# A change to a kernel

A Trainium2 kernel in Tile. Each change is traced through the code before it is run; then its result is given, and at the end why.

## The inputs

The reference program's inputs, by name, type and shape:

~~~text
x: float32 [4, 64, 128, 128]
L0_conv_fg_w1: float32 [16, 64]
L0_conv_fg_w2: float32 [64, 16]
L0_conv_q_w: float32 [64, 64]
L0_conv_q_b: float32 [64]
L0_conv_sr1_w: float32 [64, 64, 8, 8]
L0_conv_sr1_b: float32 [64]
L0_conv_ln1_g: float32 [64]
L0_conv_ln1_b: float32 [64]
L0_conv_kv1_w: float32 [64, 128]
L0_conv_kv1_b: float32 [128]
L0_conv_sr2_w: float32 [64, 64, 16, 16]
L0_conv_sr2_b: float32 [64]
L0_conv_ln2_g: float32 [64]
L0_conv_ln2_b: float32 [64]
L0_conv_kv2_w: float32 [64, 128]
L0_conv_kv2_b: float32 [128]
L0_conv_dw_w: float32 [64, 1, 3, 3]
L0_conv_proj_w: float32 [64, 64]
L0_conv_proj_b: float32 [64]
L1_conv_gn1_w: float32 [64]
L1_conv_gn1_b: float32 [64]
L1_conv_afno_w1: float32 [2, 4, 16, 16]
L1_conv_afno_b1: float32 [2, 4, 16]
L1_conv_afno_w2: float32 [2, 4, 16, 16]
L1_conv_afno_b2: float32 [2, 4, 16]
L1_conv_gn2_w: float32 [64]
L1_conv_gn2_b: float32 [64]
L1_conv_fe_w: float32 [64, 64]
L1_conv_fe_b: float32 [64]
L1_conv_g1_w: float32 [128, 64]
L1_conv_g1_b: float32 [128]
L1_conv_bn1_g: float32 [128]
L1_conv_bn1_b: float32 [128]
L1_conv_bn1_rm: float32 [128]
L1_conv_bn1_rv: float32 [128]
L1_conv_ca_w1: float32 [8, 128]
L1_conv_ca_b1: float32 [8]
L1_conv_ca_w2: float32 [128, 8]
L1_conv_ca_b2: float32 [128]
L1_conv_g2_w: float32 [64, 128]
L1_conv_g2_b: float32 [64]
L1_conv_bn2_g: float32 [64]
L1_conv_bn2_b: float32 [64]
L1_conv_bn2_rm: float32 [64]
L1_conv_bn2_rv: float32 [64]
L1_conv_g3_w: float32 [16, 64]
L1_conv_g3_b: float32 [16]
L1_conv_shared_w: float32 [2, 64, 64]
L1_conv_shared_b: float32 [2, 64]
L1_conv_expert_w: float32 [16, 64, 64]
L1_conv_expert_b: float32 [16, 64]
L2_conv_w1: float32 [64, 64, 20, 20]
L3_conv_spa_in_w: float32 [256, 64]
L3_conv_spa_conv_w: float32 [128, 1, 4]
L3_conv_spa_conv_b: float32 [128]
L3_conv_spa_xproj_w: float32 [36, 128]
L3_conv_spa_dt_w: float32 [128, 4]
L3_conv_spa_dt_b: float32 [128]
L3_conv_spa_A_log: float32 [128, 16]
L3_conv_spa_D: float32 [128]
L3_conv_spa_out_w: float32 [64, 128]
L3_conv_spe_in_w: float32 [32, 8]
L3_conv_spe_conv_w: float32 [16, 1, 4]
L3_conv_spe_conv_b: float32 [16]
L3_conv_spe_xproj_w: float32 [33, 16]
L3_conv_spe_dt_w: float32 [16, 1]
L3_conv_spe_dt_b: float32 [16]
L3_conv_spe_A_log: float32 [16, 16]
L3_conv_spe_D: float32 [16]
L3_conv_spe_out_w: float32 [8, 16]
L3_conv_spa_gn_w: float32 [64]
L3_conv_spa_gn_b: float32 [64]
L3_conv_spe_gn_w: float32 [64]
L3_conv_spe_gn_b: float32 [64]
L3_conv_att_w: float32 [2]
~~~

## The kernel

This version passes the check below. Parts that the changes do not touch are left out, as marked.

~~~python
from contextlib import ExitStack, contextmanager
import ml_dtypes
import numpy as np
import concourse.bass as bass
import concourse.tile as tile
from concourse import mybir
F32 = mybir.dt.float32
BF16 = mybir.dt.bfloat16
AF = mybir.ActivationFunctionType
ALU = mybir.AluOpType
AX = mybir.AxisListType
PSUM = bass.MemoryType.PSUM
DRAM = bass.MemoryType.DRAM
NB, C, N = 4, 64, 128
HW = N * N
NM = 20
KEYS = 320
NE, TOPK = 16, 4
NS = 16
KW = 65
ZC = 33
RUN = 60
CW = KW + 4
RZ = CW * N
CR = 7
# ... lines 26 to 29 left out
class Pack:
    def __init__(self):
        self.parts, self.at, self.n = [], {}, 0
    def add(self, name, a):
        a = np.asarray(a, np.float32)
        a = a.reshape(a.shape[0], -1) if a.ndim != 1 else a.reshape(-1, 1)
        self.at[name] = (a.shape[0], self.n, a.shape[1])
        self.parts.append(a)
        self.n += a.shape[1]
    def array(self):
        out = np.zeros((128, self.n), np.float32)
        for (rows, c0, w), a in zip(self.at.values(), self.parts):
            out[:rows, c0 : c0 + w] = a
        return out
def both(a):
    return np.concatenate([a, a], 0)
def blocks(a, n):
    out = np.zeros((n * a.shape[0], n * a.shape[1]), np.float32)
    for i in range(n):
        out[i * a.shape[0] : (i + 1) * a.shape[0], i * a.shape[1] : (i + 1) * a.shape[1]] = a
    return out
def spread(a, n):
    out = np.zeros((a.shape[0], n, a.shape[1], n), np.float32)
    for i in range(n):
        out[:, i, :, i] = a
    return out.reshape(a.shape[0] * n, a.shape[1] * n)
def head_cols(a):
    out = np.zeros(a.shape[:-1] + (4, 32), np.float32)
    out[..., :16] = a.reshape(a.shape[:-1] + (4, 16))
    return out.reshape(a.shape[:-1] + (128,))
def mode_order():
    out = []
    for t in range(4):
        one = [(2 * t + 1 + a, p) for a in range(2) for p in range(NM)]
        out.append(one + [((-q) % NM, (-p) % NM) for q, p in one] + [((0, 10, 9, 11)[t], p) for p in range(NM)])
    return out
def transform_tables():
    t = {}
    i = np.arange(N, dtype=np.float64)
    th = 2 * np.pi / N
    ang = lambda a, b: th * np.outer(a, b)
    ar, ai = np.arange(65), np.arange(1, 64)
    t["fh"] = np.concatenate([np.cos(ang(i, ar)), -np.sin(ang(i, ai))], 1)
# ... lines 73 to 81 stand in the diff
    t["hcos"], t["hsin"] = c32, s32
    by_32 = np.arange(N).reshape(2, 2, 32).transpose(1, 0, 2).reshape(N)
    t["zr"] = np.concatenate([c32.T, -s32.T], 0)[:, by_32]
    t["zi"] = np.concatenate([s32.T, c32.T], 0)[:, by_32]
    a32 = np.where(k32 == 0, 1.0, 2.0)[:, None] / N
    t["iw"] = np.concatenate([a32 * c32.T, -a32 * s32.T], 0)
    m = np.arange(NM)
    cm, sm = np.cos(ang(i, m)), np.sin(ang(i, m))
    t["wl2"] = np.concatenate([cm, sm], 1)
    f = th * (m[:, None] + m[None, :])
    al2, be2 = 1 - np.sin(f), np.cos(f)
    r1 = cm[:, None, :] * al2[None] - sm[:, None, :] * be2[None]
    r2 = -sm[:, None, :] * al2[None] - cm[:, None, :] * be2[None]
    neg = (-m) % NM
    for name, r in (("r1", r1), ("r2", r2)):
        t[name] = r
        t[name + "n"] = r[:, neg][:, :, neg]
    ker = np.exp(-0.5 * np.arange(-4, 5, dtype=np.float32) ** 2)
# ... lines 100 to 106 left out
    mask = (np.abs(np.fft.fftfreq(N)) <= 0.25).astype(np.float64)
    gs = blur(N)
    c1, s1 = np.cos(ang(i, m + 1)), np.sin(ang(i, m + 1))
    ht = [cm, -sm, -s1, -c1]
    wt = [cm, sm, c1, s1]
    g = np.stack([(gs @ a).T for a in ht], 1)
    wi = np.stack([((gs @ a) * mask[:, None]).T for a in wt], 0)
    t["gq"] = np.zeros((100, N, 32))
    t["wiq"] = np.zeros((4, 32, N))
    for quarter, rows in enumerate(mode_order()):
        for a in range(5):
            for i, (q, p) in enumerate(rows[20 * a : 20 * a + 20]):
                t["gq"][20 * a + i, :, a:20:5] = g[p].T
# ... lines 120 to 126 left out
    t["ident"] = np.eye(128)
    t["gm8"] = (c128[:, None] // 8 == c128[None] // 8) / 16.0
    last = CW * (N % CR)
# ... lines 130 to 134 left out
    share = np.where(np.arange(128) < 64, 1 - odd, odd)
    t["gme"] = np.stack([np.broadcast_to((c128[:, None] // 16 == b) * share[:, None] / 16.0, (128, 128)) for b in range(NB)], 1)
    t["goh"] = (c128[:, None] // 16 == np.arange(4)[None]).astype(np.float64)
    t["fold"] = (c128[:, None] == np.arange(C)[None]) / HW
    t["half"] = (c128[:, None] == np.arange(C)[None]) * 0.5
    p = np.arange(128)
    t["mine"] = p[:, None] // 64 + np.array([[0.0, 2.0]])
    e = np.arange(NE)
    t["lt"] = np.broadcast_to((e[None, :] < e[:, None]).reshape(1, -1), (128, NE * NE))
    t["sg"] = np.where((p[:, None] >= 64) & (p[None] < 64), -1.0, 1.0)
    i64 = np.eye(64)
    t["hsum"] = np.block([[i64, i64], [i64, -i64]])
    t["hneg"] = np.block([[-i64, i64], [i64, i64]])
    return t
def layouts(inp):
    tb = transform_tables()
    L0 = {k[8:]: np.asarray(v) for k, v in inp.items() if k.startswith("L0_conv_")}
    L1 = {k[8:]: np.asarray(v) for k, v in inp.items() if k.startswith("L1_conv_")}
# ... lines 153 to 162 stand in the diff
    a.add("projb", both(L0["proj_b"]))
    for i in ("1", "2"):
        a.add("kvk" + i, head_cols(L0[f"kv{i}_w"][:, :C]))
        a.add("kvv" + i, L0[f"kv{i}_w"][:, C:])
        kb = head_cols(L0[f"kv{i}_b"][:C]).reshape(4, 32).copy()
        kb[:, 16] = 4.0
        a.add("kb" + i, kb.reshape(128))
        a.add("vb" + i, L0[f"kv{i}_b"][C:])
        a.add("srb" + i, np.broadcast_to(L0[f"sr{i}_b"], (128, C)))
        a.add("lng" + i, L0[f"ln{i}_g"])
        a.add("lnb" + i, L0[f"ln{i}_b"])
    a.add("dw", L0["dw_w"].reshape(C, 9))
    sr1 = L0["sr1_w"].reshape(C, C, 8, 4, 2).transpose(4, 1, 2, 3, 0)
    out["sr1"] = np.ascontiguousarray(sr1.reshape(128, 32, C))
    sr2 = L0["sr2_w"].reshape(C, C, 16, 8, 2).transpose(4, 1, 2, 3, 0)
    out["sr2"] = np.ascontiguousarray(sr2.reshape(128, 128, C))
    for k in ("w1t", "hcos", "hsin", "zr", "zi", "iw", "gm8", "fold", "half", "mine", "lt", "sg", "wl2", "hsum", "hneg"):
        a.add(k, both(tb[k]) if k == "iw" else tb[k])
    for i in ("1", "2"):
        w, bb = L1["afno_w" + i], L1["afno_b" + i].reshape(2, C)
        wr, wi = (np.zeros((C, C), np.float32) for _ in range(2))
        for n in range(4):
            at = slice(16 * n, 16 * n + 16)
            wr[at, at], wi[at, at] = w[0, n], w[1, n]
        a.add("aw" + i, np.concatenate([np.concatenate([wr, wi], 1), np.concatenate([wi, wr], 1)], 0))
# ... lines 188 to 194 left out
    a.add("fe", blocks(L1["fe_w"].T, 2))
    a.add("sh", both(np.concatenate([L1["shared_w"][s].T for s in range(2)], 1)))
    a.add("shb", L1["shared_b"].reshape(128))
    a.add("ew", both(L1["expert_w"].transpose(2, 0, 1)))
    a.add("eb", both(L1["expert_b"].T))
    for k in ("g1_w", "ca_w1", "ca_w2", "g2_w", "g3_w"):
        a.add(k, L1[k].T)
# ... lines 202 to 207 left out
    for rows in mode_order():
        for q, p in rows[:40] + rows[80:]:
            mw.append(np.concatenate([w1[:, :, p, q], w1[:, :, (-p) % NM, (-q) % NM]], 0))
# ... lines 211 to 222 left out
    for name, n in (("spa", 1), ("spe", 8)):
        w = {k[4:]: v for k, v in L3.items() if k.startswith(name + "_")}
        di, r = w["dt_w"].shape
        rep = lambda v: np.repeat(v, n, axis=0)
        groups = lambda m: m if n == 1 else np.einsum("cd,gh->gcdh", m, eye).reshape(n * m.shape[0], n * m.shape[1])
        inw = w["in_w"].T
        d.add(name + "_in", both(groups(inw[:, :di])))
        d.add(name + "_z", both(groups(inw[:, di:])))
        cw = rep(w["conv_w"][:, 0]).T
        for j in range(2):
            rows = [np.broadcast_to(cw[2 * j + i], (64, 128)) for i in range(2)]
            d.add(f"{name}_c{j}", np.concatenate(rows, 0))
# ... lines 235 to 237 left out
        d.add(name + "_dt", spread(w["dt_w"].T, n))
# ... lines 239 to 241 left out
        al = rep(w["A_log"]).reshape(8, 16, 2, 8)
        d.add(name + "_al", al.transpose(1, 3, 0, 2).reshape(128, 16))
        d.add(name + "_d", rep(w["D"]))
        ow = w["out_w"].T
# ... lines 246 to 249 left out
    for k in ("gm16w", "gme", "goh", "ident"):
# ... lines 251 to 255 left out
class Net:
    def __init__(self, tc, aps, at, out):
        self.tc, self.nc, self.d, self.at, self.out = tc, tc.nc, aps, at, out
        self.turn = 0
        self.pair = False
    def ps(self, tag):
        if tag == "pt":
            self.pair = not self.pair
            tag = "s" if self.pair else "pt"
        if tag == "s":
            return self.ps_pair()[:, :512]
        return self.bank(tag)
    def ps_pair(self):
        return self.psum.tile([128, 1024], F32, tag="s", name="ps_s", bufs=self.psbufs["s"])
    def mm(self, out, lhsT, rhs, start=True, stop=True):
        self.nc.tensor.matmul(out, lhsT, rhs, start=start, stop=stop)
    def move(self, out, in_):
# ... lines 273 to 275 left out
        else:
            self.nc.scalar.copy(out, in_)
    def unpack(self, pool, which):
        name = "pack_" + which
        t = pool.tile(list(self.d[name].shape), F32, name=name)
# ... lines 281 to 285 left out
    def norm_affine(self, pool, mv, gm, w, b, eps, rows=128):
        nc = self.nc
        n = mv.shape[0]
# ... lines 289 to 299 left out
        nc.scalar.activation(sd, p2[:rows, 0:1], AF.Sqrt, bias=eps[:rows])
# ... lines 301 to 309 left out
    def layers_0_to_2(self, x2s, x2k):
        tc, nc = self.tc, self.nc
        with ExitStack() as ctx:
            const = ctx.enter_context(tc.tile_pool(name="const", bufs=1))
# ... lines 314 to 320 left out
            with tc.tile_pool(name="big", bufs=4) as big, tc.tile_pool(name="srw", bufs=1) as srw:
                self.big = big
# ... lines 323 to 325 left out
                for b in range(NB):
                    with self.banks(f"a{b}", s=2, pt=2, m=2):
                        xf = self.spectral_gate(b)
                        kT, va, hold = self.keys_values(b, xf)
                    with self.banks(f"b{b}", s=3, pt=3, o=1, m=1):
                        xc = self.attention(b, xf, kT, va)
                    hold.close()
                    with self.banks(f"c{b}", s=2, pt=2, m=2):
                        self.fourier_mixing(b, xc)
                        self.experts(b, xc)
                        self.hartley(b, xc)
            with self.banks("d", s=2, pt=2, m=2):
                self.hartley_back(x2s, x2k)
    @contextmanager
    def banks(self, name, **bufs):
        with self.tc.tile_pool(name="psum_" + name, bufs=1, space=PSUM) as self.psum:
            self.psbufs = bufs
            yield
    def bank(self, tag):
# ... lines 345 to 352 stand in the diff
            f"p ({' '.join(names)}) -> p {' '.join(names)}", **{n: s for n, s in zip(names[1:], shape[2:])}
        ) if len(shape) > 2 else t
    def spectral_gate(self, b):
        nc, k = self.nc, self.k
        xh = self.big_tile(128, C, N)
        src = self.d["x"][b].rearrange("c h w -> h c w")
        for i in range(2):
            nc.sync.dma_start(xh[:, 32 * i : 32 * i + 32, :], src[:, 32 * i : 32 * i + 32, :])
        A = self.big_tile(128, N, C)
        for c4 in range(0, C, 4):
            p = self.ps("pt")
# ... lines 364 to 450 stand in the diff
            p = self.ps("pt")
            for i in range(4):
                w = 2 * (w4 + i)
                self.mm(p[:, 128 * i : 128 * i + 128], Cw[:, w : w + 2, :].rearrange("s w c -> s (w c)"), k("ih"))
            src = p.rearrange("p (w a i) -> p i a w", w=4, a=8)
            for a in range(2):
                self.move(xf[:, 8 * a : 8 * a + 8, :, w4 : w4 + 4], src[:, 8 * a : 8 * a + 8])
        return xf
    def keys_values(self, b, xf):
        nc, k = self.nc, self.k
        xflat = xf.rearrange("p i a w -> p (i a w)")
        sr2 = self.big_tile(128, 128, C)
        nc.scalar.dma_start(sr2, self.d["sr2"])
        hold = ExitStack()
        kp = hold.enter_context(self.tc.tile_pool(name=f"kv{b}", bufs=1))
        xsT = kp.tile([64, KEYS], F32, name="xsT")
        def normed(p, rows, path, at):
            xs = kp.tile([128, C], F32, name="xs", bufs=2)[:rows]
            nc.vector.tensor_tensor(xs, p[:rows, :C], k("srb" + path)[:rows], ALU.add)
            st = kp.tile([128, 6], F32, name="lnst", bufs=2)[:rows]
            nc.vector.bn_stats(st, xs)
            mv = kp.tile([128, 2], F32, name="lnmv", bufs=2)[:rows]
            nc.vector.bn_aggr(mv, st)
            sd = kp.tile([128, 1], F32, name="lnsd", bufs=2)[:rows]
            nc.scalar.activation(sd, mv[:, 1:2], AF.Sqrt, bias=self.eps[:rows])
            nc.vector.reciprocal(sd, sd)
            nc.vector.tensor_scalar(xs, xs, mv[:, 0:1], sd, ALU.subtract, ALU.mult)
            pt = self.ps("m")
            nc.tensor.transpose(pt[:C, :rows], xs, k("ident")[:rows, :rows])
            nc.vector.tensor_scalar(
                xsT[:, at : at + rows], pt[:C, :rows], k("lng" + path), k("lnb" + path), ALU.mult, ALU.add
# ... lines 482 to 499 left out
        pk, pv = self.ps("s"), self.ps("pt")
        for i, (at, n) in enumerate(((0, 256), (256, 64))):
# ... lines 502 to 506 left out
        for par in range(2):
            src = pv[:64, 128 * par : 128 * par + 128].rearrange("p (a w) -> p a w", a=8)
            nc.vector.tensor_scalar(vp[0][:, 1 + par : 16 + par : 2, 1:17], src, k("vb1"), None, ALU.add)
        src = pv[:64, 256:320].rearrange("p (a w) -> p a w", a=8)
        nc.vector.tensor_scalar(vp[1][:, 1:9, 1:9], src, k("vb2"), None, ALU.add)
        for i, (v, par, step, wd, at) in enumerate(
            ((vp[0], 0, 2, 16, 0), (vp[0], 1, 2, 16, 128), (vp[1], 0, 1, 8, 256))
        ):
            o = vd[:, at : at + 8 * wd].rearrange("p (a w) -> p a w", a=8)
            for tap in range(9):
                dy, dx = divmod(tap, 3)
                win = v[:, dy + par : dy + par + 7 * step + 1 : step, dx : dx + wd]
# ... lines 519 to 524 left out
            pt = self.ps("m")
            self.mm(pt[:rows, :C], vd[:, at : at + rows], k("ident")[:C, :C])
            nc.vector.tensor_copy(va[:rows, i, :, 0:16], pt[:rows, :C].rearrange("p (h d) -> p h d", h=4))
        return kT, va, hold
    def attention(self, b, xf, kT, va):
        nc, k = self.nc, self.k
        xc = self.big_tile(128, 64, N)
# ... lines 532 to 534 left out
        ring = [self.big_tile(128, 16, 512) for _ in range(2)]
        with self.tc.tile_pool(name=f"at{b}", bufs=2) as ap:
            qs, us, os, ns = {}, {}, {}, {}
            def slot(n, i):
                return ring[n % 2][:, i, :]
            def queries(n):
                ps = []
                for m in (n, n + 1):
                    wp, i2 = m % 2, m // 2
                    half = slice(64 * wp, 64 * wp + 64)
                    ps.append(self.bank("om"[wp]))
                    self.mm(ps[-1], k("qw")[half], xflat[half, 512 * i2 : 512 * i2 + 512])
                for m, p in enumerate(ps):
                    qs[n + m] = ap.tile([128, 512], F32, name="qT", bufs=4)
                    nc.scalar.activation(qs[n + m], p, AF.Identity, bias=k("qb"))
            def maxima(n, j, pair):
                ps = []
                for h in (2 * pair, 2 * pair + 1):
                    hd = slice(32 * h, 32 * h + 32)
                    ps.append(self.bank("s"))
                    self.mm(ps[-1][:, :KEYS], qs[n][hd, 128 * j : 128 * j + 128], kT[hd, :KEYS])
                for i, p in enumerate(ps):
                    at = 64 * pair + 32 * i + 16
                    nc.vector.tensor_reduce(self.nmz[n % 2][:, j, at : at + 1], p[:, :KEYS], AX.X, ALU.max, negate=True)
            def lowered(n):
                p = self.ps("m")
                for j in range(4):
                    nc.tensor.transpose(p[:, 128 * j : 128 * j + 128], self.nmz[n % 2][:, j, :], k("ident"))
                us[n] = ap.tile([128, 512], F32, name="uT")
                nc.vector.tensor_tensor(us[n], p, qs.pop(n), ALU.add)
            def weights(n, i):
                kt, pair = divmod(i, 2)
                rows = slice(0, 128 if kt < 2 else 64)
                ps = []
                for h in (2 * pair, 2 * pair + 1):
                    hd = slice(32 * h, 32 * h + 32)
                    ps.append(self.bank("pt"))
                    self.mm(ps[-1], kT[hd, 128 * kt : 128 * kt + 128], us[n][hd, :])
                for q, p in enumerate(ps):
                    nc.scalar.activation(slot(n, 2 * i + q)[rows], p[rows], AF.Exp)
            def sums(n, kt):
                if kt == 0:
                    os[n] = self.bank("o")
                rows = slice(0, 128 if kt < 2 else 64)
                for h in range(4):
                    self.mm(
                        os[n][32 * h : 32 * h + 32, :],
                        va[rows, kt, h, :],
                        slot(n, 4 * kt + h)[rows],
# ... lines 584 to 586 left out
                if kt == 2:
                    del us[n]
                    o = ap.tile([128, 512], F32, name="o")
                    nc.scalar.copy(o, os.pop(n))
                    os[n] = o
            def divided(n):
                p = self.ps("m")
                o = os.pop(n)
                for j in range(4):
                    nc.tensor.transpose(p[:, 128 * j : 128 * j + 128], o[:, 128 * j : 128 * j + 128], k("ident"))
# ... lines 597 to 600 left out
                nc.vector.tensor_tensor(
                    ns[n], v[:, :, 0:16], r.unsqueeze(2).to_broadcast([128, 16, 16]), ALU.mult
                )
            def turned(n):
                p = self.ps("m")
                v = ns.pop(n).rearrange("p (j h) d -> p j (h d)", j=4)
                for j in range(4):
                    nc.tensor.transpose(p[:C, 128 * j : 128 * j + 128], v[:, j, :], k("ident"))
                ns[n] = ap.tile([C, 512], F32, name="nT")
                nc.scalar.copy(ns[n], p[:C])
# ... lines 611 to 621 left out
            for n in range(32):
                do = lambda when, f, *a, n=n: todo.append((6 * n + when, len(todo), f, (n, *a)))
# ... lines 624 to 631 left out
                for kt, when in enumerate((11.6, 14.6, 15.5)):
                    do(when, sums, kt)
                do(20.4, divided)
                do(25.4, turned)
                do(29.4, projected)
            E = mybir.EngineType
            with self.tc.manual_schedule(engines={E.PE, E.DVE, E.Activation}):
# ... lines 639 to 641 left out
    def turned(self, xc):
        T = self.big_tile(128, C, 2, 64)
        for h4 in range(0, 64, 4):
            p = self.ps("pt")
            for i in range(4):
                self.nc.tensor.transpose(p[:, 128 * i : 128 * i + 128], xc[:, h4 + i, :], self.k("ident"))
            self.move(
                T[:, :, :, h4 : h4 + 4].rearrange("w c a h -> w h a c"), p.rearrange("w (h a c) -> w h a c", h=4, a=2)
            )
        return T.rearrange("w c a h -> w c (a h)")
    def fourier_mixing(self, b, xc):
        nc, k = self.nc, self.k
        with self.tc.tile_pool(name=f"fm{b}", bufs=1) as fp, self.tc.tile_pool(name=f"fmw{b}", bufs=3) as fw:
            st = fp.tile([128, 16, 6], F32, name="st1")
            for i in range(16):
                nc.vector.bn_stats(st[:, i, :], xc[:, 4 * i : 4 * i + 4, :].rearrange("p h w -> p (h w)"))
            mv = fp.tile([128, 2], F32, name="mv1")
            nc.vector.bn_aggr(mv, st.rearrange("p i s -> p (i s)"))
            s1, t1 = self.norm_affine(fp, mv, k("gm8"), k("gn1_w"), k("gn1_b"), self.eps)
            T = self.turned(xc)
            U = self.big_tile(128, 32, 3, C)
            for c4 in range(0, C, 4):
                p = self.ps("pt")
                for i in range(4):
                    self.mm(p[:, 128 * i : 128 * i + 128], T[:, c4 + i, :], k("w1t", N))
                for t in range(3):
                    self.move(
                        U[:, :, t, c4 : c4 + 4].rearrange("h k c -> h c k"),
                        p.rearrange("h (c t k) -> h t c k", c=4, t=4)[:, t],
                    )
            X = fp.tile([128, 32, 32], F32, name="X")
            for k0 in (0, 16):
                p = self.ps("s")
                for t, tab in enumerate(("hcos", "hsin")):
                    for g in range(4):
                        at = slice(k0 + 4 * g, k0 + 4 * g + 4)
# ... lines 678 to 684 left out
                xk = fw.tile([128, 512], F32, name="xk", bufs=2)
                self.move(xk, p)
                p = self.ps("s")
                for i in range(4):
                    nc.tensor.transpose(p[:, 128 * i : 128 * i + 128], xk[:, 128 * i : 128 * i + 128], k("ident"))
# ... lines 690 to 698 left out
            aw = [fp.tile([128, 128], F32, name=f"aw{i}") for i in range(2)]
            for i in range(2):
                nc.gpsimd.tensor_tensor(aw[i], k(f"aw{i + 1}"), k("sg"), ALU.mult)
            o1 = fp.tile([128, 32, 32], F32, name="o1")
            for k0 in (0, 16):
                p = self.ps("s")
                self.mm(p, aw[0], X[:, k0 : k0 + 16, :].rearrange("p a b -> p (a b)"))
                nc.scalar.activation(
                    o1[:, k0 : k0 + 16, :].rearrange("p a b -> p (a b)"), p, AF.Gelu, bias=k("ab1")
                )
            o2 = fp.tile([64, 32, C], F32, name="o2")
            for k0 in range(0, 32, 8):
# ... lines 711 to 718 left out
                nc.vector.tensor_tensor(
                    o2[:, k0 : k0 + 8, :],
                    p[:64].rearrange("p (a c) -> p a c", a=8),
                    k("ab2").unsqueeze(1).to_broadcast([64, 8, C]),
                    ALU.add,
                )
            Z = self.big_tile(128, 32, 2, C)
            for c8 in range(0, C, 8):
                p = self.ps("pt")
                for i in range(8):
                    for h in range(2):
                        for r, tab in enumerate(("zr", "zi")):
# ... lines 731 to 736 left out
                src = p.rearrange("p (c a h) -> p a c h", c=8, a=2)
                for a in range(2):
                    self.move(Z[:, :, a, c8 : c8 + 8].rearrange("p h c -> p c h"), src[:, a])
            s1p = fp.tile([128, 1], F32, name="s1p")
            nc.vector.tensor_scalar(s1p, s1, 1.0, None, ALU.add)
            st2 = fp.tile([128, 16, 6], F32, name="st2")
            for i in range(8):
                ps = [self.ps("pt") for _ in range(2)]
                for j in range(4):
                    for h, p in enumerate(ps):
                        rows = slice(64 * h, 64 * h + 64)
# ... lines 748 to 752 left out
                for h, p in enumerate(ps):
                    h0 = 32 * h + 4 * i
                    at = xc[:, h0 : h0 + 4, :].rearrange("p h w -> p (h w)")
                    tmp = fw.tile([128, 512], F32, name="tmp")
                    nc.scalar.activation(tmp, at, AF.Identity, bias=t1, scale=s1p)
# ... lines 758 to 762 left out
    def gate_constants(self, const):
# ... lines 764 to 766 left out
        for i, (n, lin) in enumerate(((128, "g1_b"), (64, "g2_b"))):
            bn = f"bn{i + 1}_"
            sd = const.tile([n, 1], F32, name=bn + "sd")
            nc.scalar.activation(sd, k(bn + "rv"), AF.Sqrt, bias=self.eps[:n])
# ... lines 771 to 776 left out
            self.bn.append((s, t))
        self.wsel = [const.tile([128, 128], F32, name=f"wsel{i}") for i in range(2)]
    def experts(self, b, xc):
        nc, k = self.nc, self.k
        E = mybir.EngineType
        with self.tc.tile_pool(name=f"ex{b}", bufs=1) as ep, self.tc.tile_pool(name=f"exw{b}", bufs=3) as ew:
            feats = self.big_tile(128, 8192)
            ysh = [self.big_tile(128, 8, 1024) for _ in range(2)]
            gs = ep.tile([128, 16], F32, name="gs")
            px = lambda i: slice(512 * i, 512 * i + 512)
            piece = lambda i: xc[:, 4 * i : 4 * i + 4, :].rearrange("p h w -> p (h w)")
            acc = lambda i: ysh[i // 8][:, i % 8, :]
            def features(i):
                hn = ew.tile([128, 512], F32, name="hn")
                nc.vector.tensor_scalar(hn, piece(i), self.s2, self.t2, ALU.mult, ALU.add)
                p = self.bank("pt")
                self.mm(p, k("fe"), hn)
                nc.scalar.activation(feats[:, px(i)], p, AF.Gelu, bias=k("fe_b"), accum_out=gs[:, i : i + 1])
            def pair(i, w, bias, out):
                p = self.ps_pair()
                for a in range(2):
                    half = slice(64 * a, 64 * a + 64)
                    self.mm(p[:, 512 * a : 512 * a + 512], w[half], feats[half, px(i)])
                nc.scalar.activation(out, p, AF.Gelu, bias=bias)
            def shared(i):
                pair(i, k("sh"), k("shb"), acc(i))
            def column(lhsT, rhs, n):
                p = self.bank("m")
# ... lines 805 to 808 left out
            def chosen(i, p):
                y = ew.tile([128, 1024], F32, name="y")
                pair(i, self.wsel[p], eb[:, p : p + 1], y)
                nc.vector.scalar_tensor_tensor(acc(i), y, gate[:, p : p + 1], acc(i), ALU.mult, ALU.add)
            def added(i):
                p = self.bank("pt")
# ... lines 815 to 817 left out
            gf, h1, a1, sg, h2 = (tile_(n, m) for n, m in ((64, "gf"), (128, "h1"), (8, "a1"), (128, "sgm"), (64, "h2")))
            with self.tc.manual_schedule(engines={E.PE, E.DVE, E.Activation}):
# ... lines 820 to 826 left out
                nc.scalar.activation(h1, column(k("g1_w"), gf, 128), AF.Gelu, bias=self.bn[0][1], scale=self.bn[0][0])
                shared(2)
                nc.scalar.activation(a1, column(k("ca_w1"), h1, 8), AF.Gelu, bias=k("ca_b1"))
                shared(3)
                nc.scalar.activation(sg, column(k("ca_w2"), a1, 128), AF.Tanh, bias=k("ca_b2"))
                nc.vector.tensor_scalar(sg, sg, 0.5, 0.5, ALU.mult, ALU.add)
                nc.vector.tensor_tensor(h1, h1, sg, ALU.mult)
                shared(4)
                nc.scalar.activation(h2, column(k("g2_w"), h1, 64), AF.Gelu, bias=self.bn[1][1], scale=self.bn[1][0])
                shared(5)
                p = self.bank("m")
# ... lines 838 to 840 left out
                sj = sc.unsqueeze(1).to_broadcast([128, NE, NE])
                se = sc.unsqueeze(2).to_broadcast([128, NE, NE])
                gt, eq = (ep.tile([128, NE, NE], F32, name=m) for m in ("gtj", "eqj"))
                nc.vector.tensor_tensor(gt, sj, se, ALU.is_gt)
                nc.vector.tensor_tensor(eq, sj, se, ALU.is_equal)
                nc.vector.tensor_tensor(eq, eq, k("lt").rearrange("p (e j) -> p e j", e=NE), ALU.mult)
                nc.vector.tensor_tensor(gt, gt, eq, ALU.add)
                rank = tile_(128, "rank", NE)
                nc.vector.tensor_reduce(rank, gt, AX.X, ALU.add)
# ... lines 850 to 858 left out
                def select(i):
                    wt = ew.tile([128, C, NE], F32, name="wt", bufs=2)
                    nc.gpsimd.tensor_tensor(wt, wall, oh[:, i, :].unsqueeze(1).to_broadcast([128, C, NE]), ALU.mult)
                    at = slice(64 * (i % 2), 64 * (i % 2) + 64)
                    nc.vector.tensor_reduce(self.wsel[i // 2][:, at], wt, AX.X, ALU.add)
                def picked(name, src, n, by):
                    t = ep.tile([128, n, NE], F32, name=name + "t")
                    nc.vector.tensor_tensor(t, by, src.unsqueeze(1).to_broadcast([128, n, NE]), ALU.mult)
# ... lines 867 to 875 left out
                nc.scalar.activation(gate, gate, AF.Exp, scale=0.5)
                nc.scalar.activation(val, val, AF.Exp, scale=0.5)
# ... lines 878 to 892 left out
    def hartley(self, b, xc):
        nc, k = self.nc, self.k
        T = self.turned(xc)
        U = self.big_tile(128, 2 * NM, C)
        for c4 in range(0, C, 4):
            p = self.ps("pt")
# ... lines 899 to 904 left out
        with self.tc.tile_pool(name=f"ht{b}", bufs=1) as hp:
# ... lines 906 to 920 left out
    def hartley_back(self, x2s, x2k):
        tc, nc = self.tc, self.nc
        with tc.tile_pool(name="hb", bufs=1) as hp:
# ... lines 924 to 927 left out
            with tc.tile_pool(name="hw", bufs=4) as wp:
                for t, rows in enumerate(mode_order()):
# ... lines 930 to 941 left out
                    pairs = p[:64, :320].rearrange("o (i s b) -> o s b i", s=2, b=NB)
# ... lines 943 to 949 left out
            with tc.tile_pool(name="hs", bufs=3) as sp:
# ... lines 951 to 958 left out
                def over_q(h4):
                    dt = dts.pop(h4)
                    for bp in range(2):
                        if h4 % 8 == 0:
                            rows[bp] = (
                                sp.tile([128, 8, CW], F32, name=f"st{bp}"),
                                sp.tile([128, 8, KW], F32, name=f"sk{bp}"),
# ... lines 966 to 977 left out
                        if h4 % 8 == 4:
                            h0 = h4 - 4
# ... lines 980 to 986 left out
    def layer3(self, x2s, x2k, y1, ye):
        tc, nc = self.tc, self.nc
        self.x2s, self.x2k, self.y1, self.ye = x2s, x2k, y1, ye
        with ExitStack() as ctx:
            pool = lambda name, bufs: ctx.enter_context(tc.tile_pool(name=name, bufs=bufs))
            const = pool("c3", 1)
            self.psum = ctx.enter_context(tc.tile_pool(name="psum3", bufs=1, space=PSUM))
# ... lines 994 to 997 left out
            with tc.tile_pool(name="d3", bufs=1) as dp:
# ... lines 999 to 1020 left out
    def scan_constants(self, pool, k):
# ... lines 1022 to 1040 left out
        one = keep("one", (128, 1))
# ... lines 1042 to 1053 left out
            nc.vector.tensor_scalar(keep(key, (128, 128)), k("ident"), by, None, ALU.mult)
# ... lines 1055 to 1058 left out
    def spa_load(self, u):
        nc, n = self.nc, u["n"]
        A = self.work.tile([128, CR * CW + 2], F32, name="A0", bufs=3)
# ... lines 1062 to 1078 left out
    def spe_load(self, m, g):
        n = min(4 * CPX, GPX - 4 * CPX * m)
        A = self.A1[m % 2]
        b, half = divmod(g, 2)
        at = half * GPX + 4 * CPX * m
        src = self.image(self.x2k, b)[:, at : at + n].rearrange("(t c) x -> c t x", c=8)
        self.nc.sync.dma_start(A[8 * g : 8 * g + 8, 3:10, :n], src[:, 0:7])
        self.nc.sync.dma_start(A[64 + 8 * g : 72 + 8 * g, 2:10, :n], src)
    def spe_taps(self, u):
        A, x = self.A1[u["at"] // 4 % 2], self.spe_px(u["at"])[1]
# ... lines 1089 to 1092 left out
    def tile2(self, key, u, bufs=2):
# ... lines 1094 to 1108 left out
    def do_dt(self, u, part):
        nc, c, n = self.nc, u["c"], u["n"]
        one = lambda key: self.work.tile([128, 512], F32, name=key, bufs=1)[:, :n]
# ... lines 1112 to 1203 left out
        rows = slice(64 * (i % 2), 64 * (i % 2) + 64)
# ... lines 1205 to 1218 left out
    def spe_out(self, u):
# ... lines 1220 to 1223 left out
        rows = slice(64 * par, 64 * par + 64)
# ... lines 1225 to 1234 left out
        at = x % (2 * CPX)
        nc.scalar.copy(self.o1[rows, :, at : at + CPX], p.rearrange("p (x t) -> p t x", t=8))
        last = c == chunks - 1
# ... lines 1238 to 1254 left out
        for to, of in u.get("st", ()):
# ... lines 1256 to 1258 left out
    def scans(self, us):
# ... lines 1260 to 1317 left out
        E = mybir.EngineType
        with self.tc.manual_schedule(engines={E.PE, E.DVE, E.Activation, E.Pool}):
            for _, _, f, a in sorted(todo, key=lambda x: x[:2]):
                f(*a)
    def affine(self, b):
# ... lines 1323 to 1342 left out
        one = lambda name: sm.tile([128, 1], F32, name=name)
        s1, t1, m = one("s1"), one("t1"), one("m1")
        for of, to in ((rs, s1), (mean, m)):
# ... lines 1346 to 1359 left out
        ws, at, out = (CW, CW, KW, N), 0, []
# ... lines 1361 to 1364 left out
    def combine(self, b, i, part):
        nc, c3 = self.nc, self.c3
        R = 8
# ... lines 1368 to 1370 left out
        if part == 0:
            for hh in range(2):
                rows = slice(64 * hh, 64 * hh + 64)
                h0 = 64 * hh + R * i
# ... lines 1375 to 1381 left out
        elif part in (2, 4):
# ... lines 1383 to 1389 left out
        else:
# ... lines 1391 to 1393 left out
            for hh in range(2 if part == 5 else 0):
                h0 = 64 * hh + R * i
                nc.sync.dma_start(self.out[b, :, h0 : h0 + R, :], out[64 * hh : 64 * hh + 64])
    def run(self):
        with self.tc.tile_pool(name="dram", bufs=1, space=DRAM) as dp:
# ... lines 1399 to 1408 left out
    arrays, at = layouts({k: np.asarray(v) for k, v in inputs.items()})
# ... lines 1410 to 1420 left out
~~~

## The check

Each version is built for the chip and then run in the instruction-level simulator with its race detector on. The run must end, and the outputs must be finite and agree with the reference within bounds. A version can fail by a data race, a semaphore race, a deadlock, NaN or inf, wrong values, a read of memory that it has not written, or a refusal by the build. The simulator fills memory that was never written with NaN and refuses most reads of bytes that still belong to an earlier tile. Tile gives a tile its slot at its first write; tiles of one tag take their slots in the order in which the code first writes them, while other ready work may be reordered; a deadlock over slots is found when the kernel is built. The race detector takes semaphore waits and drains, with what follows from them, as order. Queue order serves between TensorE's matmuls and transposes, except in the row-tile case below; on another engine it does not order a compute instruction's write after an earlier compute instruction's read, whatever the distance. It also counts as data races, when nothing orders them, two engines on one PSUM bank and 32-partition quadrant, reads included; two matmuls from different row tiles of one tiling mode into one bank and quadrant; and two Pool instructions in which different Q7 cores both read or both write the same 16 partitions, the cores being counted from each operand's start partition. A wait on an engine's compute instruction covers its earlier compute instructions. Most reads of SBUF or PSUM bytes last written under another tensor's name are refused, padding included.

## Change 1, to the kernel above

~~~diff
--- before.py
+++ after.py
@@ -73,9 +73,9 @@
     cc, ss = np.cos(ang(i, i)), np.sin(ang(i, i))
     t["dre"] = np.concatenate([cc, -ss], 1) / N
     t["dim"] = np.concatenate([ss, cc], 1) / N
-    t["icos"], t["isin"] = cc / N, ss / N
     al = np.where((ar == 0) | (ar == 64), 1.0, 2.0)
-    t["ih"] = np.concatenate([al[:, None] * np.cos(ang(ar, i)), -2 * np.sin(ang(ai, i))], 0)
+    re, im = al[:, None] * np.cos(ang(ar, i)), -2 * np.sin(ang(ai, i))
+    t["ih"] = np.concatenate([re[:64], im, re[64:]], 0) / 2
     k32 = np.arange(32)
     c32, s32 = np.cos(ang(i, k32)), np.sin(ang(i, k32))
     t["w1t"] = np.concatenate([c32, -s32, -c32], 1) / N
@@ -153,10 +153,10 @@
     L3 = {k[8:]: np.asarray(v) for k, v in inp.items() if k.startswith("L3_conv_")}
     out = {"x": np.ascontiguousarray(inp["x"])}
     a = Pack()
-    for k in ("ident", "fh", "dre", "dim", "icos", "isin", "ih"):
+    for k in ("ident", "fh", "dre", "dim", "ih"):
         a.add(k, tb[k])
     a.add("fg1", blocks(L0["fg_w1"].T, 2))
-    a.add("fg2", blocks(L0["fg_w2"].T, 2))
+    a.add("fg2", np.tile(blocks(L0["fg_w2"].T, 2), (4, 1)))
     a.add("qw", both(head_cols(L0["q_w"])))
     a.add("qb", head_cols(L0["q_b"]))
     a.add("proj", L0["proj_w"])
@@ -345,8 +345,8 @@
         return self.psum.tile([128, 512], F32, tag=tag, name="ps_" + tag, bufs=self.psbufs[tag])
     def big_tile(self, *shape):
         size = int(np.prod(shape[1:]))
-        assert size <= 8192
-        t = self.big.tile([128, 8192], F32, tag="big", name="big")
+        assert size <= 8320
+        t = self.big.tile([128, 8320], F32, tag="big", name="big")
         t = t[: shape[0], :size]
         names = "abcd"[: len(shape) - 1]
         return t.rearrange(
@@ -364,87 +364,137 @@
             for i in range(4):
                 self.mm(p[:, 128 * i : 128 * i + 128], xh[:, c4 + i, :], k("fh"))
             self.move(A[:, :, c4 : c4 + 4].rearrange("w s c -> w c s"), p.rearrange("w (c s) -> w c s", c=4))
-        S1 = self.big_tile(128, C, N)
-        S2 = self.big_tile(128, C, N)
+        spec = self.big_tile(128, 32, 256)
         pairs = [(0, 64)] + [(2 * i - 1, 2 * i) for i in range(1, 32)] + [(63,)]
-        with self.tc.tile_pool(name=f"fft{b}", bufs=1) as fp, self.tc.tile_pool(name=f"ffw{b}", bufs=3) as fw:
-            for g0 in range(0, 33, 11):
-                grp = pairs[g0 : g0 + 11]
-                spec = fp.tile([128, 11, 256], F32, name="spec")
-                mag = fp.tile([128, 11, 128], F32, name="mag")
-                if g0 == 22:
-                    nc.vector.memset(spec[64:128, 10, :], 0.0)
-                for j0 in range(0, 11, 2):
-                    js = range(j0, min(j0 + 2, 11))
-                    p = self.ps("s")
-                    for j in js:
-                        at = p[:, 256 * (j - j0) : 256 * (j - j0) + 256]
-                        ks = grp[j]
-                        if ks == (0, 64):
-                            self.mm(at[0:64], A[:, 0, :], k("dre"))
-                            self.mm(at[64:128], A[:, 64, :], k("dre"))
-                        else:
-                            m = C * len(ks)
-                            re = A[:, ks[0] : ks[-1] + 1, :].rearrange("w s c -> w (s c)")
-                            im = A[:, 64 + ks[0] : 65 + ks[-1], :].rearrange("w s c -> w (s c)")
-                            self.mm(at[:m], re, k("dre"), stop=False)
-                            self.mm(at[:m], im, k("dim"), start=False)
-                    if g0 + j0 == 32:
-                        nc.scalar.copy(spec[0:64, 10, :], p[0:64, 0:256])
+        E = mybir.EngineType
+        with (
+            self.tc.tile_pool(name=f"fft{b}", bufs=1) as fp,
+            self.tc.tile_pool(name=f"ffw{b}", bufs=2) as fw,
+            self.tc.manual_schedule(engines={E.PE, E.DVE, E.Activation}),
+        ):
+            mag = self.big_tile(128, 33, 128)
+            nc.gpsimd.memset(mag[64:128, 32, :], 0.0)
+            last = fp.tile([64, 256], F32, name="last")
+            def spectrum(g):
+                p = self.ps("s")
+                for j, ks in enumerate(pairs[2 * g : 2 * g + 2]):
+                    at = p[:, 256 * j : 256 * j + 256]
+                    if ks == (0, 64):
+                        self.mm(at[0:64], A[:, 0, :], k("dre"))
+                        self.mm(at[64:128], A[:, 64, :], k("dre"))
                     else:
-                        w = 256 * len(js)
-                        nc.scalar.copy(spec[:, j0 : j0 + len(js), :].rearrange("p j f -> p (j f)"), p[:, :w])
-                    n = len(js)
-                    sq = fw.tile([128, 2, 256], F32, name="sq")
-                    sp = spec[:, j0 : j0 + n, :]
-                    nc.gpsimd.tensor_tensor(sq[:, :n], sp, sp, ALU.mult)
-                    nc.vector.tensor_tensor(mag[:, j0 : j0 + n, :], sq[:, :n, 0:128], sq[:, :n, 128:256], ALU.add)
-                mflat = mag.rearrange("p j f -> p (j f)")
-                nc.scalar.activation(mflat, mflat, AF.Sqrt)
-                hid = fp.tile([32, 11, 128], F32, name="hid")
-                for j0 in range(0, 11, 4):
-                    n = min(4, 11 - j0)
-                    p = self.ps("m")
-                    self.mm(p[:32, : 128 * n], k("fg1"), mflat[:, 128 * j0 : 128 * (j0 + n)])
+                        m = C * len(ks)
+                        re = A[:, ks[0] : ks[-1] + 1, :].rearrange("w s c -> w (s c)")
+                        im = A[:, 64 + ks[0] : 65 + ks[-1], :].rearrange("w s c -> w (s c)")
+                        self.mm(at[:m], re, k("dre"), stop=False)
+                        self.mm(at[:m], im, k("dim"), start=False)
+                rows, n = (128, 2) if g < 16 else (64, 1)
+                sp = spec[:, 2 * g : 2 * g + 2, :] if g < 16 else last.unsqueeze(1)
+                nc.scalar.copy(sp.rearrange("p j f -> p (j f)"), p[:rows, : 256 * n])
+                sq = fw.tile([128, 2, 256], F32, name="sq")[:rows, :n]
+                nc.gpsimd.tensor_tensor(sq, sp, sp, ALU.mult)
+                nc.vector.tensor_tensor(mag[:rows, 2 * g : 2 * g + n, :], sq[:, :, 0:128], sq[:, :, 128:256], ALU.add)
+            def roots(j):
+                at = mag[:, 4 * j : 4 * j + 4, :].rearrange("p j f -> p (j f)")
+                nc.scalar.activation(at, at, AF.Sqrt)
+            def hidden(g):
+                p = self.bank("m")
+                if g == 2:
+                    self.mm(p[:32, :128], k("fg1"), mag[:, 32, :])
+                    return p
+                for q in range(4):
+                    at = mag[:, 16 * g + q : 16 * g + q + 13 : 4, :]
+                    self.mm(p[32 * q : 32 * q + 32].rearrange("p (i f) -> p i f", i=4), k("fg1"), at)
+                return p
+            def active(g, p):
+                rows, w = (128, 512) if g < 2 else (32, 128)
+                hid[g] = fw.tile([128, 512], F32, name="hid")
+                nc.scalar.activation(hid[g][:rows, :w], p[:rows, :w], AF.Gelu)
+            def turned(g):
+                p = self.ps("pt")
+                for j in range(2 if g < 16 else 1):
+                    for i in range(2):
+                        at = 256 * i + 128 * j
+                        src = spec[:, 2 * g + j] if g < 16 else last
+                        rows = src.shape[0]
+                        nc.tensor.transpose(
+                            p[:, at : at + rows], src[:, 128 * i : 128 * i + 128], k("ident")[:rows, :rows]
+                        )
+                return p
+            def gates(g):
+                gt = fw.tile([128, 16, 128], F32, name="gt")
+                if g == 2:
+                    p = self.bank("m")
+                    self.mm(p[:, :128], hid[2][:32, :128], k("fg2")[:32])
+                    nc.scalar.activation(gt[:, 0], p[:, :128], AF.Tanh, scale=0.5)
+                    return gt
+                pair = self.ps_pair()
+                ps = [pair[:, :512], pair[:, 512:], self.bank("m"), self.bank("m")]
+                for i in range(4):
+                    for q in range(4):
+                        rows, at = slice(32 * q, 32 * q + 32), slice(128 * i, 128 * i + 128)
+                        self.mm(ps[q][:, at], hid[g][rows, at], k("fg2")[rows])
+                for q in range(4):
                     nc.scalar.activation(
-                        hid[:, j0 : j0 + n, :].rearrange("p j f -> p (j f)"), p[:32, : 128 * n], AF.Gelu
+                        gt[:, q : q + 13 : 4], ps[q].rearrange("p (i f) -> p i f", i=4), AF.Tanh, scale=0.5
                     )
-                for j0 in range(0, 11, 2):
-                    js = range(j0, min(j0 + 2, 11))
-                    n = len(js)
-                    p = self.ps("m")
-                    for j in js:
-                        self.mm(p[:, 128 * (j - j0) : 128 * (j - j0) + 128], hid[:, j, :], k("fg2"))
-                    gt = fw.tile([128, 2, 128], F32, name="gt")
-                    gflat = gt.rearrange("p j f -> p (j f)")[:, : 128 * n]
-                    nc.scalar.activation(gflat, p[:, : 128 * n], AF.Sigmoid)
-                    nc.gpsimd.tensor_scalar(gflat, gflat, 1.0, 1.0, ALU.mult, ALU.add)
-                    pt = self.ps("pt")
-                    for j in js:
-                        for i in range(2):
-                            o = 256 * (j - j0) + 128 * i
-                            nc.tensor.transpose(pt[:, o : o + 128], spec[:, j, 128 * i : 128 * i + 128], k("ident"))
-                    for j in js:
-                        ks = grp[j]
-                        nk = len(ks)
-                        o = 256 * (j - j0)
-                        gv = gt[:, j - j0, : C * nk].rearrange("w (k c) -> w k c", k=nk)
-                        re = pt[:, o : o + C * nk].rearrange("w (k c) -> w k c", k=nk)
-                        im = pt[:, o + 128 : o + 128 + C * nk].rearrange("w (k c) -> w k c", k=nk)
-                        step = 64 if ks == (0, 64) else 1
-                        slot = lambda S, at: S[:, :, at : at + step * (nk - 1) + 1 : step].rearrange("w c k -> w k c")
-                        nc.vector.tensor_tensor(slot(S1, ks[0]), re, gv, ALU.mult)
-                        nc.vector.scalar_tensor_tensor(slot(S2, ks[0]), im, -1.0, gv, ALU.mult, ALU.mult)
-                        if step == 1:
-                            nc.vector.tensor_tensor(slot(S1, 64 + ks[0]), im, gv, ALU.mult)
-                            nc.gpsimd.tensor_copy(slot(S2, 64 + ks[0]), slot(S1, ks[0]))
+                return gt
+            def gated(g, p, gt, S):
+                v = p.rearrange("w (i r c) -> w i r c", i=2, r=4)
+                def put(rows, at):
+                    n = rows.stop - rows.start
+                    gv = gt[:, 64 * rows.start : 64 * rows.stop].rearrange("w (r c) -> w r c", r=n)
+                    for i in range(2):
+                        out = S[:, :, 65 * i + at : 65 * i + at + n].rearrange("w c r -> w r c")
+                        nc.vector.scalar_tensor_tensor(out, gv, 3.0, v[:, i, rows], ALU.add, ALU.mult)
+                if g == 0:
+                    put(slice(0, 1), 0)
+                    put(slice(2, 4), 1)
+                    one = fw.tile([128, C], F32, name="one", bufs=1)
+                    nc.vector.tensor_scalar(one, gt[:, 64:128], 3.0, None, ALU.add)
+                    nc.vector.tensor_tensor(S[:, :, 129], one, v[:, 0, 1], ALU.mult)
+                    nc.vector.scalar_tensor_tensor(S[:, :, 64], one, -1.0, v[:, 1, 1], ALU.mult, ALU.mult)
+                elif g < 16:
+                    put(slice(0, 4), 4 * g - 1)
+                else:
+                    put(slice(0, 1), 63)
+            hid = {}
+            S = self.big_tile(128, C, 130)
+            for g in range(17):
+                spectrum(g)
+                if g % 2 and g > 2:
+                    roots((g - 3) // 2)
+            roots(7)
+            at = mag[:, 32, :]
+            nc.scalar.activation(at, at, AF.Sqrt)
+            h0 = hidden(0)
+            ps = [turned(0)]
+            active(0, h0)
+            ps.append(turned(1))
+            h1 = hidden(1)
+            active(1, h1)
+            gts = [gates(0)]
+            for g in range(17):
+                if g == 3:
+                    gts.append(gates(1))
+                if g == 9:
+                    active(2, hidden(2))
+                    gts.append(gates(2))
+                if g > 1:
+                    ps.append(turned(g))
+                gt = gts[g // 8][:, 2 * g % 16 : 2 * g % 16 + 2].rearrange("w j x -> w (j x)")
+                gated(g, ps[g], gt, S)
         Cw = self.big_tile(128, N, C)
+        cos, sin, minus = k("dre")[:, :N], k("dim")[:, :N], k("dre")[:, N:]
         for c4 in range(0, C, 4):
             p = self.ps("pt")
             for i in range(4):
                 at = p[:, 128 * i : 128 * i + 128]
-                self.mm(at, S1[:, c4 + i, :], k("icos"), stop=False)
-                self.mm(at, S2[:, c4 + i, :], k("isin"), start=False)
+                s = S[:, c4 + i, :]
+                self.mm(at[0:64], s[:, 0:64], cos, stop=False)
+                self.mm(at[64:128], s[:, 66:130], cos, stop=False)
+                self.mm(at[0:64], s[:, 65:129], minus, start=False)
+                self.mm(at[64:128], s[:, 1:65], sin, start=False)
             self.move(Cw[:, :, c4 : c4 + 4].rearrange("s w c -> s c w"), p.rearrange("s (c w) -> s c w", c=4))
         xf = self.big_tile(128, 16, 8, 64)
         for w4 in range(0, 64, 4):
~~~

### Trace

1. The hunks in order.
- Tables: `icos` and `isin` go; `ih` rows become re[0:64], im[1:64], re[64], halved.
- Pack: the two tables are dropped; `fg2` is tiled four times to [128,128].
- `big_tile`: the slot grows from 8192 to 8320 fp32, tag `big`, bufs=4.
- `spectral_gate` forward part: `S1` and `S2` go; big tiles `spec` [128,32,256], `mag` [128,33,128] and `S` [128,64,130] arrive, with `last`, `sq`, `hid`, `gt`, `one`, PSUM tags `s`, `pt`, `m`, under `manual_schedule` for PE, DVE and Activation.
- Inverse part: four matmuls per channel from `S` into two partition halves.

2. Sizes. `mag` needs 33·128 = 4224 and `S` needs 64·130 = 8320, both within the assert. `big` grows by 4·512 = 2048 bytes per partition. The two tables free 1024 bytes. Old fft pools: 11264 + 5632 + 5632 + 3·(2048 + 1024) = 31744. New: `last` 1024, `sq` 4096, `hid` 4096, `gt` 16384, `one` 256 = 25856. This phase shrinks by 4864 bytes net; the other phases inside the `big` pool grow by 1024, and their totals sit in lines left out.

3. Do the four `big` slots suffice? First writes run xh, A, then `mag` (memset) and `spec`. That fills four. `S` is first written in `gated(0)`, and xh was released by the A matmuls long before. `Cw` needs A's slot, whose last reader is `spectrum(16)`. `xf` needs `spec` or `mag`, both finished before the inverse loop. For b>0 the earlier big tiles end with `hartley`, as before.

4. PSUM in `banks("a", s=2, pt=2, m=2)`: s takes 2·2 banks, pt 2, m 2, total 8. `ps("pt")` alternates tags through `self.pair`. Each phase makes an even number of calls (16 here for A), and this phase makes 16 + 17 + 16 + 16 = 65, which is odd, so the parity differs between batches. For b=0, `pair` is False after the A loop, so `turned(0)` takes s, `turned(1)` takes pt, and even g take s. In b=1 it can be reversed. Both parities need tracing.

5. Parity one (even g on s). `turned(0)` holds an s slot until `gated(0)`. `gates(0)` takes the second s slot through `ps_pair()`; its readers are two of the four Tanh, which need only a `gt` slot. m tiles: h0 and h1 take both slots; `active(0)` and `active(1)` free them before the two `bank("m")` tiles of `gates(0)` are written. `turned(2)` comes after `gated(0)` and `gated(1)` in code. At g=3, `gates(1)` finds `turned(2)` consumed by `gated(2)`, already issued. Each wait points to an earlier instruction.

6. Parity two (odd g on s). `turned(0)` on pt, `turned(1)` on s, `pair` on the second s slot: two live. At g=3, `gates(1)` takes one s slot and `turned(3)` the other, with `turned(1)` consumed at g=1. No cycle forms.

7. SBUF rings with bufs=2. `hid`: hid[0], hid[1], then hid[2] at g=9, after `gates(0)` read hid[0]. `gt`: gts[0] serves g=0..7, gts[1] is written at g=3 into the second slot, gts[2] at g=9 waits for `gated(7)`, issued earlier. At g=9, `hidden(2)` takes an m slot, `active(2)` frees it, `gates(2)` takes the other. `sq` cycles between Pool and DVE in order.

8. Row tiles in `gates`. `hid[g][rows, at]` starts at partitions 0, 32, 64, 96, so four row tiles write `ps[0..3]`. The Trainium skill, page PSUM — Partial Sum Buffer, states that different row tiles may not reach one bank together. `pair[:, :512]` and `pair[:, 512:]` are 2048 bytes each, two banks; the m tiles are two more live tiles. Each q always writes its own bank. Slot reuse goes through the Tanh and Gelu readers.

9. Other row-tile cases. `hidden` uses K=128 with outputs at 32q, column tiles in disjoint quadrants, each a single matmul. `turned(16)` uses K=64 rows 0:64 for both transposes, the same row tile.

10. Written before read. `mag[:, 0:32]` comes from g=0..15. `mag[0:64, 32]` comes from g=16, `mag[64:128, 32]` from the memset, all before the final Sqrt. `roots` runs at g=3,5,…,15 for j=0..6; roots(6) reads pairs 24..27, written by g=12,13; `roots(7)` reads 28..31. `spectrum(16)` copies `p[:64, :256]`, exactly what `at[:64]` wrote. `turned(16)` writes columns 0:64 and 256:320; `put(slice(0,1), 63)` reads `v[:, i, 0]`, columns 256i..256i+64. `gts[2]` has only slot 0 written and `gt[:, 0:64]` is read.

11. Pool. The square reads `sp` twice and writes `sq` from the same start partition 0. The memset starts at partition 64, so counted from its start, core 0 writes `mag` 64..79. No PSUM operand reaches Pool. Each DVE op in `gated` has one PSUM input and one SBUF input.

12. Gate indices. `hidden(g)` quadrant q, block i is pair 16g+q+4i (slice q:q+13:4 gives four). `gates` matmul (q,i) yields gate [w, (k c)] for that pair, stored at `gt[:, q+4i]`. `gated(9)` reads gts[1] slots 2,3, pairs 18,19, matching `spec[:, 18:20]`. `hid` partitions 32 per quadrant match `fg2` rows [32,128] tiled four times. 1+sigmoid(x) = (3+tanh(x/2))/2, and the half is in `ih`.

13. Columns of `S`. With r = 2j+k, group g holds frequencies 4g−1..4g+2; g=1 gives 3..6, g=15 gives 59..62, g=16 gives 63. g=0 holds 0, 64, 1, 2, placed at 0, special, 1..2. Real parts fill columns 0..63, imaginary 65..128. Column 129 is Re64·gate, column 64 is −Im64·gate. All 130 are written.

14. Inverse. `cos` = cc/N, `sin` = ss/N, `minus` = −ss/N. Rows 0:64: Re_k·cos − Im_k·sin from columns 0:64 and 65:129, the old `S1·icos + S2·isin` with S2 = −Im. Rows 64:128: cos on columns 66..129 (Im1..Im63, Re64), sin on columns 1..64 (Re1..Re63, −Im64). This gives the imaginary parts for k=1..63, then Re for k=64, the order of the new `ih`.

15. Do the interleaved groups clear each other's bits? The same skill page says a start clears bits per bank and written quadrants. `at[0:64]` starts quadrants 0–1, `at[64:128]` starts 2–3, so the groups are independent. Group i closes before i+1 starts. In `spectrum(0)` the (0,64) matmuls are single, and group j=1 follows them.

16. Weighing. No deadlock, unwritten read or value error was found. The riskiest new access is the four row tiles in `gates`, closed by `ps = [pair[:, :512], pair[:, 512:], self.bank("m"), self.bank("m")]`. Remaining risk is the unseen SBUF total after step 2's growth. The forecast is a pass.

Verdict before the run: it passes the check (chance of passing: 77 in 100).

### Result

The version passed the check. It also gave the right result on a Trainium2 chip.

## Why change 1 passed

A near version failed with a data race:

~~~text
PsumBankConflict: PSUM bank conflict (core 0): PE WRITE(ps_m_407) and the earlier PE WRITE(ps_m_407) both use PSUM bank 6, partitions 0-31, and nothing orders them: the earlier instruction is PE instruction #147 and engine PE is only synchronized with PE instructions through #134. PSUM collision: two Tensor Engine matmuls from different row tiles (stationary operands at SBUF partitions 0 and 32, tiling mode 32x128) write the same PSUM bank quadrant (partitions 0-127 and 0-127) without ordering. The PE array runs different row tiles of one tiling mode concurrently; on trn2 this is NRT error 1004 (PSUM_COLLISION) at 4 or more fp32 columns per matmul and silently wrong sums at 1-2 columns.
[cut]
~~~

From that version to this one (the hunks that bear on the fault; 2 others are left out):

~~~diff
--- before.py
+++ after.py
@@ -422,16 +422,21 @@
                         )
                 return p
-            def gates(j):
-                p = self.bank("m")
-                n = 4 if j < 8 else 1
-                for q in range(n):
-                    rows = slice(32 * q, 32 * q + 32)
-                    self.mm(
-                        p[:, 128 * q : 128 * q + 128],
-                        hid[j // 4][rows, 128 * (j % 4) : 128 * (j % 4) + 128],
-                        k("fg2")[rows],
+            def gates(g):
+                gt = fw.tile([128, 16, 128], F32, name="gt")
+                if g == 2:
+                    p = self.bank("m")
+                    self.mm(p[:, :128], hid[2][:32, :128], k("fg2")[:32])
+                    nc.scalar.activation(gt[:, 0], p[:, :128], AF.Tanh, scale=0.5)
+                    return gt
+                pair = self.ps_pair()
+                ps = [pair[:, :512], pair[:, 512:], self.bank("m"), self.bank("m")]
+                for i in range(4):
+                    for q in range(4):
+                        rows, at = slice(32 * q, 32 * q + 32), slice(128 * i, 128 * i + 128)
+                        self.mm(ps[q][:, at], hid[g][rows, at], k("fg2")[rows])
+                for q in range(4):
+                    nc.scalar.activation(
+                        gt[:, q : q + 13 : 4], ps[q].rearrange("p (i f) -> p i f", i=4), AF.Tanh, scale=0.5
                     )
-                gt = fw.tile([128, 512], F32, name="gt")
-                nc.scalar.activation(gt[:, : 128 * n], p[:, : 128 * n], AF.Tanh, scale=0.5)
                 return gt
             def gated(g, p, gt, S):
~~~

The exposed place is `gates`, where the stationary operands `hid[g][rows, at]` start at SBUF partitions 0, 32, 64 and 96: four row tiles, each writing 128 fp32 columns on all 128 PSUM partitions. The rule comes from the Trainium skill, page "PSUM — Partial Sum Buffer": TensorE writes from different row tiles of one tiling mode may not meet in one bank and quadrant. The message agrees and adds that queue order does not separate them.

The near version took a single `p = self.bank("m")` and wrote `p[:, 128 * q : 128 * q + 128]` for every q. The columns were disjoint, but the bank was the same. The message names `ps_m_407` on both sides, bank 6, with stationary operands at partitions 0 and 32, which fits q=0 and q=1 of that loop.

The line that keeps this version right is `ps = [pair[:, :512], pair[:, 512:], self.bank("m"), self.bank("m")]`. Each half of `pair` is 512·4 = 2048 bytes, one bank, and the two `m` tiles are live together, so they hold two more banks. `ps[q][:, at]` keeps row tile q in its own bank for all four i, and matmuls of one row tile are ordered by the queue. The chip run also gave the right result.

The trace in hindsight. Step 8 decided it: it found the four row tiles and counted four banks behind `ps[q]`.

Step 4's count "16 + 17 + 16 + 16 = 65" of `self.ps("pt")` calls in `spectral_gate` matches the printed lines: A loop, `turned`, `Cw` loop and `xf` loop. Its "Each phase makes an even number of calls" is false: `keys_values` prints one, in `pk, pv = self.ps("s"), self.ps("pt")`. With it the printed calls up to there come to 66, so the claim that the parity differs between batches is unsupported. Nothing hangs on it, because steps 5 and 6 traced both parities.

Step 11's "Each DVE op in `gated` has one PSUM input and one SBUF input" is false for `nc.vector.tensor_scalar(one, gt[:, 64:128], 3.0, None, ALU.add)`, which has no PSUM input; no DVE op there has two PSUM inputs, so this does no harm.

Step 3's "end with `hartley`" rested partly on left-out lines. The result settles the SBUF total that steps 2 and 16 left open: the build found room for the 2048 extra bytes per partition of `big`.

To carry over. When a change stacks small-K stationary operands at partitions 0, 32, 64 and 96, list the PSUM bank that each row tile writes. Row tiles of one tiling mode that write one bank and quadrant collide even on disjoint columns, so each needs a bank or quadrant of its own, or a wait or an explicit drain between them.
